# A change to a kernel

A Trainium2 kernel in raw Bass. Each change is traced through the code before it is run; then its result is given, and at the end why.

## The inputs

From the reference program:

~~~python
kernel_name = 'mk_adaln_ffn_d1_seqx_r2_bef02c'
_drawn_inputs = setup_inputs
def setup_inputs(seed: int=0):
    np.random.seed(seed)
    _w = jnp.asarray
    def _rec_inputs():
        import jax
        import jax.numpy as jnp
        _rk = jax.random.key(seed)
        x = -0.000125 + 0.9999 * jax.random.normal(jax.random.fold_in(_rk, 1), (8, 512, 2048), jnp.float32)
        _lenS = 512 - jax.random.randint(jax.random.fold_in(_rk, 7), (8,), 0, max(1, 512 // 4) + 1, jnp.int32)
        _lenS2 = 512 - jax.random.randint(jax.random.fold_in(_rk, 8), (8,), 0, max(1, 512 // 4) + 1, jnp.int32)
        itok_B_3_7 = jax.random.randint(jax.random.fold_in(_rk, 11), (8,), 3, 8, jnp.int32)
        return (x, itok_B_3_7)
    x, itok_B_3_7 = _rec_inputs()
    def _L0_cond_setup():
        import jax, jax.numpy as jnp
        import numpy as np
        RANK = 16
        ALPHA = 16.0
        SCALING = ALPHA / RANK
        N_ADAPTERS = 8
        IN_F = 2048
        OUT_F = 2048
        BATCH = 4
        SEQ = 1024
        key = jax.random.key(seed)
        kx, ka, kb, ki = jax.random.split(key, 4)
        x = jax.random.normal(kx, (BATCH, SEQ, IN_F), dtype=jnp.float32)
        A = jax.random.normal(ka, (N_ADAPTERS, OUT_F, RANK), dtype=jnp.float32) * 0.02
        B = jax.random.normal(kb, (N_ADAPTERS, RANK, IN_F), dtype=jnp.float32) * 0.02
        adapter_ids = jax.random.randint(ki, (BATCH,), 0, N_ADAPTERS, dtype=jnp.int32)
        return {'x': x, 'A': A, 'B': B, 'adapter_ids': adapter_ids}
    _L0_cond_all = _L0_cond_setup()
    _L0_cond_in = {k: v for k, v in _L0_cond_all.items() if k in ('A', 'B')}
    del _L0_cond_all
    def _L0_ffn_setup():
        import jax, jax.numpy as jnp
        import numpy as np
        TOP_K = 2
        SCALING = 32.0 / 64.0
        key = jax.random.key(seed)
        ks = jax.random.split(key, 6)
        Bsz, S, Din, Dout, R, E = (4, 1024, 2048, 2048, 64, 16)
        x = jax.random.normal(ks[0], (Bsz, S, Din), dtype=jnp.float32)
        base_w = jax.random.normal(ks[1], (Dout, Din), dtype=jnp.float32) * 0.02
        base_b = jax.random.normal(ks[2], (Dout,), dtype=jnp.float32) * 0.02
        A = jax.random.normal(ks[3], (R, Din), dtype=jnp.float32) * (1.0 / np.sqrt(Din))
        B = jax.random.normal(ks[4], (E, Dout, R), dtype=jnp.float32) * 0.02
        router_w = jax.random.normal(ks[5], (E, Din), dtype=jnp.float32) * 0.02
        return {'x': x, 'base_w': base_w, 'base_b': base_b, 'A': A, 'B': B, 'router_w': router_w}
    _L0_ffn_all = _L0_ffn_setup()
    _L0_ffn_in = {k: v for k, v in _L0_ffn_all.items() if k in ('base_w', 'base_b', 'A', 'B', 'router_w')}
    del _L0_ffn_all
    return {'x': x, 'itok_B_3_7': itok_B_3_7, 'L0_cond_A': _L0_cond_in['A'], 'L0_cond_B': _L0_cond_in['B'], 'L0_ffn_base_w': _L0_ffn_in['base_w'], 'L0_ffn_base_b': _L0_ffn_in['base_b'], 'L0_ffn_A': _L0_ffn_in['A'], 'L0_ffn_B': _L0_ffn_in['B'], 'L0_ffn_router_w': _L0_ffn_in['router_w']}
def setup_inputs(seed=0):
    import zlib
    import numpy as np
    out = dict(_drawn_inputs(seed))
    spreads = {}
    factors = {'L0_ffn_base_b': 2.768, 'L0_ffn_A': 8.0, 'L0_ffn_B': 8.0, 'L0_ffn_router_w': 8.0}
    for name, (base, spread) in spreads.items():
        noise = np.random.default_rng([zlib.crc32(name.encode()), seed]).standard_normal(out[name].shape)
        drawn = base * np.exp(spread * noise) if base else spread * noise
        out[name] = jnp.asarray(drawn.astype(out[name].dtype))
    for name, factor in factors.items():
        out[name] = (out[name] * factor).astype(out[name].dtype)
    return out
~~~

## The kernel

This version passes the check below. Parts that the changes do not touch are left out, as marked.

~~~python
from contextlib import ExitStack
import concourse.bass as bass
from concourse import mybir
F32 = mybir.dt.float32
F32R = mybir.dt.float32r
I32 = mybir.dt.int32
U32 = mybir.dt.uint32
ALU = mybir.AluOpType
ACT = mybir.ActivationFunctionType
AX = mybir.AxisListType
P = 128
BANK = 512
RING = 8
XRING = 8
def adaln_ffn(nc, x, itok, cond_A, cond_B, base_w, base_b, ffn_A, ffn_B, router_w, out):
    NB, T, D = x.shape
    NAD, _, RK = cond_A.shape
    E, O, R = ffn_B.shape
    NT = T // P
    NC = D // BANK
    KD = D // P
    KC = KD // NC
    OC = O // BANK
    EH = E // 2
    NP = E // 2
    MT = OC * NT
    assert T == BANK and NB * RK == P and NAD * RK == P and 2 * R == P and EH * RK == P and D == O
    W_GROUPS = O // (NT * P)
    PIECES = 2 * W_GROUPS
    NW = PIECES * KD
    TB_R, TB = 2 * RK, 3 * RK
    SQ = 32
    RS = (R + E + SQ - 1) // SQ
    NQ = P // SQ
    BK = 2 * RK
    ET = BANK // P
    EG = 4
    GROUPS = E // EG * OC
    PER_C = E // EG
    WB = 4
    WN = BANK // 2
# ... lines 42 to 50 left out
    with ExitStack() as ctx:
        def sb(name, shape, dt=F32):
            return ctx.enter_context(nc.sbuf_tensor(name, shape, dt))
        def sem(name):
            return ctx.enter_context(nc.semaphore(name))
        def f32(ap):
            return ap.bitcast(F32)
        g_dram = nc.dram_tensor("g_hilo", (2, P, O), F32, kind="Internal").ap()
# ... lines 59 to 62 left out
        with (nc.sbuf_tensor("early", [P, 2, RING, WN], F32) as early,
              nc.sbuf_tensor("early_u", [P, 2, 2, EG, ET * R], F32) as early_u):
# ... lines 65 to 71 left out
        xT = sb("xT", [P, XRING, T])
# ... lines 73 to 76 left out
        bxp = tmp[:, 0, :]
        bx = sb("bx", [P, T])
        ident = sb("ident", [P, P])
        spread = sb("spread", [P, 2, P], F32R)
# ... lines 81 to 87 left out
        ssum = sb("ssum", [P, NT])
        rs = sb("rs", [P, NT])
        top = sb("top", [P, NT, 8])
        xh = xT[:, :, :].rearrange("p a (h m) -> p (a h) m", h=2)
        sel = xT[:, 0, 0:NT * 2 * E].rearrange("p (t k e) -> p t k e", t=NT, k=2)
        comb = xT[:, 1, 0:NT * E].rearrange("p (t e) -> p t e", t=NT)
        wt2 = xT[:, 1, 128:128 + 2 * NT].rearrange("p (t k) -> p t k", t=NT)
        topf = xT[:, 1, 256:256 + 2 * NT].rearrange("p (t k) -> p t k", t=NT)
        topi = xT[:, 1, 384:384 + 8 * NT].bitcast(U32).rearrange("p (t k) -> p t k", t=NT)
        combk = xT[:, 2:4, :].rearrange("p a (t e k) -> p (a t) e k", e=E, k=RK)
        flat = bexpT[:, :, :, :].rearrange("p c a o -> p (c a o)")
        def carve(at, n):
            return flat[:, at:at + n]
        conda_q = carve(0, D).rearrange("p (n f) -> p n f", n=NAD)
# ... lines 102 to 111 left out
        BR = O // P
# ... lines 113 to 116 left out
        ps = ctx.enter_context(nc.psum_tensor("ps", [P, 8, BANK], F32))
        HB, ACC, MISC, BXB = 2, 4, 6, 7
# ... lines 119 to 135 left out
        s_xe, s_bxq = sem("x_transposed"), sem("bx_products")
        s_bxhi, s_bxlo = sem("bx_partial_hi"), sem("bx_partial_lo")
        s_bxp, s_lg, s_rep, s_bx = sem("bx_partial"), sem("logits"), sem("bx_spread"), sem("bx_copied")
        s_lm, s_exp, s_comb, s_ct = sem("logits_minus_max"), sem("exp"), sem("comb"), sem("comb_transposed")
# ... lines 140 to 145 left out
        DVE_PER_FRONT = 17
        def need(eng, s, v):
            if v > 0:
                eng.wait_ge(s, v)
        class Batch:
            def __init__(self, n):
                self.n, self.half, self.q = n, n // 2, n % 2
        def batches(step):
            for n in range(NB):
                step(Batch(n), Batch(n + 1) if n + 1 < NB else None)
        def is_last(f):
            return f.n + 1 >= NB
        X_AT = {82 + 3 * j // 2: j for j in range(KD)}
        BX_AFTER = {90: 4, 101: 8}
        SLOT_AT = {103: 8, 106: 9, 109: 10, 112: 11, 115: 12, 119: 13, 123: 14}
        SLOT_LAG = 4
        GA_AFTER, SEL_AFTER = 42, 62
        BT_AT, FA_AT, GA_AT, SEL_AT = 24, 36, 56, 72
        H_AFTER = 122
        E_AT = {30: 0, 50: 1, 62: 2, 74: 3, 82: 4, 88: 5, 92: 6, 99: 7, 107: 8, 116: 9}
        E_LATE = {0: 10, 1: 11, 2: 12, 3: 13, 5: 14, 6: 15}
        E_SLOT = (0, 1, 2, 4, 3, 0, 1, 2, 0, 1, 3, 4, 5, 6, 0, 1)
        E_LOAD_AT = {31: 3, 32: 4, 51: 5, 62: 6, 63: 7, 89: 8, 93: 9, 102: 10, 103: 11, 106: 12, 110: 13, 117: 14, 120: 15}
        PIECE_AT, X0_AT = {26: 5, 51: 6, 64: 7}, 32
        GLO_AT = 40
        XRES_AT, XQ_AT = {81: 0, 97: 1, 112: 2, 119: 3}, 108
        EB = 0
        WIDE_FROM = 2 * NT
        def e_bank(g):
            return EB if g >= len(E_AT) or g % 2 else HB
        def e_where(g):
            return g // PER_C, g % 2, g // 2 % 2
        def e_users(g):
            return [k for k in range(g) if E_SLOT[k] == E_SLOT[g]]
# ... lines 180 to 191 left out
        def load_small(eng, qs):
            for q in qs:
                eng.dma_start(ffna_q[q * SQ:(q + 1) * SQ, 0:R // SQ, :], ffna_v[q]).then_inc(s_small, 16)
                eng.dma_start(ffna_q[q * SQ:q * SQ + E, R // SQ, :], router_w[:, q * BANK:(q + 1) * BANK])\
                   .then_inc(s_small, 16)
        def load_cond_b(eng, qs):
            for q in qs:
                eng.dma_start(condb_q[q * SQ:(q + 1) * SQ], condb_v[q]).then_inc(s_condb, 16)
        T_FIRST = {m: (2 * m, 2 * m + 1) for m in range(8)}
        T_AHEAD = {12: (0,), 13: (1,), 14: (2,), 15: (3, 4)}
        T_AT = {0: (5, 6), 1: (7,), 4: (8, 9), 5: (10, 11), 6: (12, 13), 7: (14, 15)}
        REFILL_AT = {4: 0, 8: 1}
        def bx_before(m):
            return {4: range(0, KD), 8: range(KD, 2 * KD)}.get(m, ())
        def ring_place(f, j):
            return (j + KD // 2) % KD if f.n > 1 else j
        H_LO_AT = 1
        BXP_AT = 8
        SPREAD_AT, MAX_AT, EXP_AT, TOP_AT, COMB_AT, COMBK_AT = 9, 9, 9, 10, 11, 12
        REP_AT, CT_AT = 10, 13
        UP_AT = {13: 0, 14: 1}
        def load_xquad(eng, b, g, qs):
            for q in qs:
                eng.dma_start(xquad[q * SQ:(q + 1) * SQ, g], x_q[b, g, q]).then_inc(s_xquad[g], 16)
        def load_x0(eng, qs):
            for q in qs:
                eng.dma_start(xquad0[q * SQ:(q + 1) * SQ], x_0[q]).then_inc(s_x0[q // 2], 16)
        def load_w(eng, n, qs):
            need(eng, s_wt, (n - WB + 1) * KD)
            for q in qs:
                eng.dma_start(w_in[n % WB][q * SQ:(q + 1) * SQ], w_q[n, q]).then_inc(s_load[q // 2][n % WB], 16)
        def load_xres(eng, b, c):
            eng.dma_start(xres[:, :, c * BANK:(c + 1) * BANK],
                          x_v[b, :, :, c * BANK:(c + 1) * BANK]).then_inc(s_xres[c], 16)
        def load_first_xres(eng, k, h):
            eng.wait_ge(s_wt, (5 + k % 2) * KD)
            half = slice(h * (P // 2), (h + 1) * (P // 2))
            ts, cols = slice(k % 2 * 2, k % 2 * 2 + 2), slice(k // 2 * 2 * BANK, (k // 2 + 1) * 2 * BANK)
            eng.dma_start(xres[half, ts, cols], x_v[0, half, ts, cols]).then_inc(s_xres[k], 16)
        def xquad_free(eng, f, g):
            eng.wait_ge(s_xe, (2 * f.n + g + 1) * KD)
        def load_cond_a(eng, h):
            half = slice(h * (P // 2), (h + 1) * (P // 2))
            eng.dma_start(conda_q[half], condA_q[half]).then_inc(s_conda, 16)
        def tile_bank(n, m):
            return (ACC, ACC + 1)[m % 2] if n * MT + m < WIDE_FROM else (ACC, ACC + 1, EB, EB + 1)[m % 4]
        def adapter(eng, b):
            return eng.value_load(tok[0:1, b:b + 1], min_val=0, max_val=NAD - 1)
        block = ctx.enter_context(nc.Block())
        @block.sync
        def _(sp):
            def store_g(g):
                sp.wait_ge(s_glo, g + 1)
                sp.dma_start(g_dram[:, :, g * BANK:(g + 1) * BANK].rearrange("l p o -> p l o"),
                             g_out[g]).then_inc(s_gst[g], 16)
# ... lines 247 to 305 left out
            def step(b, f):
                for c in range(OC):
                    if f is None and c == OC - 1:
                        for t in range(NT):
                            sp.wait_ge(s_out, b.n * MT + NT * c + t + 1)
                            sp.dma_start(out_v[b.n, :, t, c * BANK:(c + 1) * BANK],
                                         xres[:, t, c * BANK:(c + 1) * BANK]).then_inc(s_store[c], 16)
                        continue
                    if f is not None and c < 2 and not is_last(f):
                        xquad_free(sp, f, c)
                        load_xquad(sp, f.n + 1, c, range(0, NQ // 2))
                    sp.wait_ge(s_out, b.n * MT + NT * (c + 1))
                    sp.dma_start(out_v[b.n, :, :, c * BANK:(c + 1) * BANK],
                                 xres[:, :, c * BANK:(c + 1) * BANK]).then_inc(s_store[c], 16)
                    if f is None:
                        continue
                    load_gm(f.n, c)
                    if c > 0:
                        reload(b, f, c - 1)
                if f is not None:
                    reload(b, f, OC - 1)
            def reload(b, f, c):
                sp.wait_ge(s_store[c], b.n * 16 + 16)
                load_xres(sp, f.n, c)
# ... lines 330 to 333 left out
        def _(pool):
            pool.memset(ffna_q[:, R // SQ, :], 0.0).then_inc(s_const, 1)
            pool.wait_ge(s_const, 1)
            pool.memset(ident[:, :], 0.0).then_inc(s_idn, 1)
            pool.wait_ge(s_idn, 1)
            pool.affine_select(out=ident[:, :], in_=ident[:, :], compare_op=ALU.not_equal, fill=1.0, base=0,
                               pattern=[[-1, P]], channel_multiplier=1).then_inc(s_idn, 1)
            fills = [(f32(gm_r[64:P, :]), 0.0), (table[:, :, :], 0.0), (f32(sbx_r[64:P, :, :]), 1.0)]
            pool.wait_ge(s_idn, 2)
            for n, (where, value) in enumerate(fills):
                pool.memset(where, value).then_inc(s_const, 1)
                pool.wait_ge(s_const, n + 2)
            pool.iota(iota_e[:, :], [[1, E]], base=0, channel_multiplier=0,
                      allow_small_or_imprecise_dtypes=True).then_inc(s_iota, 1)
            pool.wait_ge(s_iota, 1)
            pool.wait_ge(s_tok, 16)
            ids = [adapter(pool, b) for b in range(NB)]
            pool.wait_ge(s_bias, 16)
            pool.tensor_copy(bias_n[:, 1, :].bitcast(F32R), bias_n[:, 0, :]).then_inc(s_biashi, 1)
            pool.wait_ge(s_biashi, 1)
            pool.tensor_tensor(bias_n[:, 2, :].bitcast(F32R), bias_n[:, 0, :], bias_n[:, 1, :], ALU.subtract)\
                .then_inc(s_biaslo, 1)
            pool.wait_ge(s_bT, KC)
            pool.wait_ge(s_biaslo, 1)
            for b in range(NB):
                pool.tensor_copy(bT[:, :, b // 2, b % 2 * RK:(b % 2 + 1) * RK],
                                 bT_all[:, :, bass.ds(ids[b], 1), :].rearrange("p j n k -> p j (n k)"))\
                    .then_inc(s_bsel, 1)
            def front(f):
                pool.wait_ge(s_table, 4)
                need(pool, s_h, (f.n - 1) * 2 * OC)
                need(pool, s_lg, f.n - 1)
                pool.tensor_copy(cur[:, f.q, :], table[:, f.n, :]).then_inc(s_cur, 1)
                pool.wait_ge(s_cur, f.n + 1)
                pool.wait_ge(s_sbhi, f.n + 1)
                pool.tensor_tensor(sbx_r[32:64, f.q, :], bx[32:64, :], f32(sbx_r[32:64, f.q, :]), ALU.subtract)\
                    .then_inc(s_sblo, 1)
                pool.wait_ge(s_sblo, f.n + 1)
                if f.n == 0:
                    pool.wait_ge(s_ef, max(g for g in range(GROUPS) if E_SLOT[g] == 2) + 1)
                for h in range(2):
                    pool.wait_ge(s_uhi, f.n * 2 + h + 1)
                    pool.tensor_tensor(u_r[:, f.q, 1, h, :], tmp[:, h, :], f32(u_r[:, f.q, 0, h, :]),
                                       ALU.subtract).then_inc(s_ulo, 1)
            pool.wait_ge(s_biaslo, 1)
            front(Batch(0))
            def step(b, f):
                if f is not None:
                    front(f)
            batches(step)
        @block.scalar
        def _(act):
            def copy(dst, src):
                return act.activation(dst, src, ACT.Copy)
# ... lines 388 to 402 left out
            def copy_experts(g):
                act.wait_ge(s_ef, g + 1)
                for at, there, count in ((0, s_a, NB), (0, s_bT, KC), (1, s_fat, 2), (1, s_sm, 1),
                                         (2, s_xe, 2 * KD)):
                    if g == PER_C * at:
                        act.wait_ge(there, count)
                c, q, i = e_where(g)
                src = ps[:, e_bank(g):e_bank(g) + 2, :].rearrange("p b o -> p (b o)")\
                    .rearrange("p (a h m) -> p a m h", a=EG, h=2)
                dst = bexpT[q * R:(q + 1) * R, c, i * EG:(i + 1) * EG, :].rearrange("r a (m h l) -> r l a m h", h=2, l=2)
                for l in range(2):
                    ins = copy(dst[:, l], src[l * R:(l + 1) * R])
                ins.then_inc(s_ec, 1)
            def last_g_hi():
                g = W_GROUPS - 1
                act.wait_ge(s_wmm, NW)
                act.wait_ge(s_ulo, 2)
                copy(g_out[g][:, 0, :].bitcast(F32R), ps[:, ACC + g % 2, :]).then_inc(s_ghi, 1)
            def h_hi(b, c):
                for h in range(2):
                    act.wait_ge(s_h, (b.n * OC + c) * 2 + h + 1)
                    if h == 0:
                        need(act, s_acc, (b.n * OC + c - 1) * NT)
                    copy(h_r[:, c % 2, 0, h, :], ps[:, HB + h, :]).then_inc(s_hhi, 1)
            def slot(f, m, refill=True):
                if refill and m in REFILL_AT and not is_last(f):
                    xquad_free(act, f, REFILL_AT[m])
                    load_xquad(act, f.n + 1, REFILL_AT[m], range(NQ // 2, NQ))
                if m == BXP_AT:
                    act.wait_ge(s_bxq, (f.n + 1) * 2 * KD)
                    if f.n < 2:
                        act.wait_ge(s_gst[2 * f.n + 1], 16)
                    need(act, s_ulo, f.n * 2)
                    copy(bxp, ps[:, BXB, :]).then_inc(s_bxp, 1)
                    need(act, s_rep, f.n)
                    copy(bxs_r[:, 0, :], ps[:, BXB, :]).then_inc(s_bxhi, 1)
                if m == EXP_AT:
                    act.wait_ge(s_lm, f.n + 1)
                    act.activation(ex[:, :, :], ex[:, :, :], ACT.Exp).then_inc(s_exp, 1)
                if m == REP_AT:
                    act.wait_ge(s_rep, f.n + 1)
                    need(act, s_up, f.n * 2)
                    need(act, s_sblo, f.n)
                    copy(bx[:, :], ps[:, BXB, :]).then_inc(s_bx, 1)
                    act.wait_ge(s_bx, f.n + 1)
                    need(act, s_acc, (f.n - 1) * MT)
                    copy(sbx_r[0:64, f.q, :], bx[0:64, :]).then_inc(s_sbhi, 1)
                if m == COMBK_AT:
                    act.wait_ge(s_comb, f.n + 1)
                    for a in range(2):
                        copy(combk[:, 2 * a:2 * a + 2].rearrange("p t e k -> p (t e) k"),
                             comb[:, 2 * a:2 * a + 2].rearrange("p t e -> p (t e)").unsqueeze(2)
                             .to_broadcast([P, 2 * E, RK])).then_inc(s_combk, 1)
                if m in UP_AT:
                    h = UP_AT[m]
                    act.wait_ge(s_up, f.n * 2 + h + 1)
                    if f.n == 1:
                        act.wait_ge(s_ef, GROUPS)
                    copy(u_r[:, f.q, 0, h, :], tmp[:, h, :]).then_inc(s_uhi, 1)
            first = Batch(0)
            for n in range(NW):
# ... lines 464 to 474 left out
                if n in E_AT:
                    copy_experts(E_AT[n])
                if n in SLOT_AT:
                    if SLOT_AT[n] in UP_AT:
                        act.wait_ge(s_gst[2], 16)
                    slot(first, SLOT_AT[n], False)
            act.wait_ge(s_wmm, NW)
            h_hi(first, 0)
            last_g_hi()
            act.wait_ge(s_wt, NW)
            load_xquad(act, 1, 1, (2, 3))
            def step(b, f):
                for c in range(OC):
                    for t in range(NT):
                        if t == H_LO_AT:
                            if c < OC - 1:
                                h_hi(b, c + 1)
                            elif f is not None:
                                h_hi(f, 0)
                        if b.n == 0 and c * NT + t in E_LATE:
                            copy_experts(E_LATE[c * NT + t])
                        if f is not None:
                            slot(f, c * NT + t)
            batches(step)
        @block.vector
        def _(dve):
# ... lines 501 to 511 left out
            def take_a():
                dve.wait_ge(s_conda, 32)
                for b in range(NB):
                    dve.tensor_copy(a_t[:, :, b * RK:(b + 1) * RK],
                                    conda_q[:, bass.ds(ids[b], 1), :].rearrange("p n (r k) -> p (n r) k", k=RK))\
                       .then_inc(s_a, 1)
            def ffna_transposes():
                dve.wait_ge(s_small, 2 * NQ * 16)
                by_r = ffna_q.rearrange("p t (l r) -> p r t l", l=SQ)
                to_r = ffnaT.rearrange("p r (t l) -> p r t l", l=SQ)
                for h in range(2):
                    part = slice(h * KD // 2, (h + 1) * KD // 2)
                    dve.transpose(to_r[:, part], by_r[:, part]).then_inc(s_fat, 1)
# ... lines 525 to 534 left out
            def b_transposes():
                dve.wait_ge(s_condb, 16 * NQ)
                for i in range(KC):
                    dve.transpose(bT_all[:, 4 * i:4 * i + 4, :, :].rearrange("p j n k -> p j (n k)")
                                  .rearrange("p j (t l) -> p j t l", l=SQ),
                                  condb_q[:, :, i * P:(i + 1) * P].rearrange("p t (j l) -> p j t l", l=SQ))\
                       .then_inc(s_bT, 1)
# ... lines 542 to 557 left out
            def take_g(g):
                dve.wait_ge(s_wmm, (g + 1) * 2 * KD)
                if g >= 2:
                    dve.wait_ge(s_gst[g - 2], 16)
                dve.tensor_copy(g_out[g][:, 0, :].bitcast(F32R), ps[:, ACC + g % 2, :]).then_inc(s_ghi, 1)
                g_lo(g)
            def g_lo(g):
                dve.wait_ge(s_ghi, g + 1)
                dve.tensor_tensor(g_out[g][:, 1, :].bitcast(F32R), ps[:, ACC + g % 2, :], g_out[g][:, 0, :],
                                  ALU.subtract).then_inc(s_glo, 1)
            def h_lo(b, c):
                for h in range(2):
                    dve.wait_ge(s_hhi, (b.n * OC + c) * 2 + h + 1)
                    dve.tensor_tensor(h_r[:, c % 2, 1, h, :], ps[:, HB + h, :], f32(h_r[:, c % 2, 0, h, :]),
                                      ALU.subtract).then_inc(s_hlo, 1)
            def x_transpose(f, k):
                g, j = k // KD, k % KD
                place = ring_place(f, j)
                cols = slice(j * SQ, (j + 1) * SQ)
                if f.n == 0:
                    src = xquad0[:, g * KD // 2:(g + 1) * KD // 2, cols]
                    if k == 0:
                        for half in range(2):
                            dve.wait_ge(s_x0[half], NQ // 2 * 16)
                else:
                    src = xquad[:, g, :, cols]
                    if j == 0:
                        dve.wait_ge(s_xquad[g], f.n * NQ * 16)
                if g == 0 and place == 0:
                    need(dve, s_ct, f.n * 2)
                if f.n < 2 and g == 0 and j in (KD // 2, 3 * KD // 4):
                    dve.wait_ge(s_ef, [e for e in range(GROUPS) if E_SLOT[e] == j // 4 + 1][f.n] + 1)
                need(dve, s_bxq, f.n * 2 * KD + (0 if f.n == 2 and g == 0 else k - KD + 1))
                dve.transpose(xh[:, place, :].rearrange("p (t l) -> p t l", l=SQ), src).then_inc(s_xe, 1)
            def slot(f, m, x_too=True):
                base = f.n * DVE_PER_FRONT
                at = {MAX_AT: 0, TOP_AT: 1, COMB_AT: 10}.get(m, 0)
                count = [at]
                def link(ins):
                    count[0] += 1
                    return ins.then_inc(s_dve, 1)
                def after(n=None):
                    dve.wait_ge(s_dve, base + (count[0] if n is None else n))
                def wide(ap):
                    return ap.unsqueeze(2).to_broadcast([P, NT, E])
                for j in (T_FIRST if f.n == 1 else T_AT).get(m, ()) if x_too else ():
                    x_transpose(f, 2 * j)
                    x_transpose(f, 2 * j + 1)
                if m == MAX_AT:
                    dve.wait_ge(s_bxp, f.n + 1)
                    dve.wait_ge(s_bxhi, f.n + 1)
                    dve.tensor_tensor(bxs_r[:, 1, :], bxp, f32(bxs_r[:, 0, :]), ALU.subtract).then_inc(s_bxlo, 1)
                    dve.wait_ge(s_lg, f.n + 1)
                    lg = ps[:, MISC, 0:NT * E].rearrange("p (t e) -> p t e", t=NT)
                    link(dve.tensor_reduce(mx[:, :], lg, AX.X, ALU.max))
                    after()
                    dve.tensor_tensor(ex[:, :, :], lg, wide(mx[:, :]), ALU.subtract).then_inc(s_lm, 1)
                if m == TOP_AT:
                    dve.wait_ge(s_exp, f.n + 1)
                    link(dve.tensor_reduce(ssum[:, :], ex[:, :, :], AX.X, ALU.add))
                    after()
# ... lines 619 to 630 left out
                            link(ins)
                    link(dve.scalar_tensor_tensor(out=rs[:, :], in0=top[:, :, 0], scalar=1e-6, in1=top[:, :, 1],
                                                  op0=ALU.add, op1=ALU.add))
                if m == COMB_AT:
                    after()
                    link(dve.reciprocal(ssum[:, :], rs[:, :]))
                    link(dve.tensor_copy(topf[:, :, :], topi[:, :, 0:2]))
# ... lines 638 to 645 left out
                        link(dve.tensor_tensor(sel[:, :, k, :], sel[:, :, k, :], wide(wt2[:, :, k]), ALU.mult))
                    after()
                    dve.tensor_tensor(comb[:, :, :], sel[:, :, 0, :], sel[:, :, 1, :], ALU.add).then_inc(s_comb, 1)
                if m in UP_AT:
                    h = UP_AT[m]
                    dve.wait_ge(s_ct, f.n * 2 + h + 1)
                    dve.wait_ge(s_bx, f.n + 1)
                    need(dve, s_ulo, f.n * 2 - 2 + h + 1)
# ... lines 654 to 656 left out
            for n in range(NW):
# ... lines 658 to 674 left out
                if n >= GLO_AT and n % (2 * KD) == GLO_AT % (2 * KD):
                    take_g(n // (2 * KD) - 1)
                if n - SLOT_LAG in SLOT_AT:
                    slot(first, SLOT_AT[n - SLOT_LAG], False)
            h_lo(first, 0)
            g_lo(W_GROUPS - 1)
            def step(b, f):
                for c in range(OC):
                    for t in range(NT):
                        m = c * NT + t
                        if t == H_LO_AT:
                            if c < OC - 1:
                                h_lo(b, c + 1)
                            elif f is not None:
                                h_lo(f, 0)
                        if f is not None and m == MT - 1:
                            slot(f, m)
                        dve.wait_ge(s_acc, b.n * MT + m + 1)
                        if b.n == 0 and m % 2 == 0:
                            dve.wait_ge(s_xres[c // 2 * 2 + t // 2], 32)
                        elif t == 0:
                            dve.wait_ge(s_xres[c], b.n * 16 + 32)
                        xs = xres[:, t, c * BANK:(c + 1) * BANK]
                        dve.tensor_tensor(xs, ps[:, tile_bank(b.n, m), :], xs, ALU.add).then_inc(s_out, 1)
                        if f is not None and m < MT - 1:
                            slot(f, m)
                        if b.n + 2 < NB:
                            for j in T_AHEAD.get(m, ()):
                                x_transpose(Batch(b.n + 2), 2 * j)
                                x_transpose(Batch(b.n + 2), 2 * j + 1)
            batches(step)
        @block.tensor
        def _(pe):
            pe.wait_ge(s_idn, 2)
            def flip(bank, at, src, n=P):
                return pe.transpose(ps[:, bank, at:at + n], src, ident[0:n, 0:n])
            def w_product(n):
# ... lines 712 to 719 left out
            def expert_flips(g):
                pe.wait_ge(s_ein[E_SLOT[g]], 32 * (len(e_users(g)) + 1))
                need(pe, s_ec, g - 1 if g < len(E_AT) else g)
                for k in range(2 * EG):
                    ins = flip(e_bank(g) + k // 4, k % 4 * P, e_in[E_SLOT[g]][:, k // 2, k % 2 * P:(k % 2 + 1) * P])
                ins.then_inc(s_ef, 1)
            def ga_products():
                pe.wait_ge(s_fat, 2)
                for s in range(KD):
                    ins = pe.matmul(ps[0:R + E, MISC, 0:P], ffnaT[:, s, 0:R + E], a_t[:, s, :], start=(s == 0),
                                    stop=(s == KD - 1))
                ins.then_inc(s_sm, 1)
            def sel_products():
                pe.wait_ge(s_grs, 1)
                for b in range(NB):
                    ins = pe.matmul(ps[:, MISC, P + b * E:P + (b + 1) * E], grT[:, b].rearrange("e g k -> e (g k)"),
                                    ident[0:E, 0:E], start=True, stop=True)
                ins.then_inc(s_sel, 1)
            def h_products(b, c):
                pe.wait_ge(s_cur, b.n + 1)
                if b.n == 0:
                    pe.wait_ge(s_ec, max(PER_C * (c + 1), len(E_AT) - 1))
                for h in range(2):
                    need(pe, s_hlo, (b.n * OC + c - 1) * 2 + h + 1)
                    for j in range(4):
                        ins = pe.matmul(ps[32 * j:32 * j + 32, HB + h, :], cur[:, b.q, 0:2 * RK],
                                        bexpT[:, c, 4 * h + j, :], start=True, stop=True)
                    ins.then_inc(s_h, 1)
            def tile_products(b, c, t):
                m = c * NT + t
                acc = ps[:, tile_bank(b.n, m), :]
                if b.n == 0 and m == 0:
                    pe.wait_ge(s_biasrow, 32)
                if m == 0:
                    pe.wait_ge(s_ulo, b.n * 2 + 2)
                    pe.wait_ge(s_sblo, b.n + 1)
                if t == 0:
                    pe.wait_ge(s_gm[c], b.n * 64 + 64)
                    pe.wait_ge(s_hlo, (b.n * OC + c) * 2 + 2)
                if b.n == 0 and m == 1:
                    pe.wait_ge(s_glo, W_GROUPS)
                if b.n * MT + m < WIDE_FROM + 2:
                    need(pe, s_out, b.n * MT + m - 1)
                else:
                    pe.wait_ge(s_out, b.n * MT + m - 3)
                if b.n == 0 and m == WIDE_FROM + 2:
                    pe.wait_ge(s_ec, GROUPS)
                tok_t = slice(t * P, (t + 1) * P)
                for h in range(2):
                    hi, lo = h_r[:, c % 2, 0, h, :], h_r[:, c % 2, 1, h, :]
                    pe.matmul(acc, u_r[:, b.q, 0, h, tok_t], hi, start=(h == 0), stop=False)
                    pe.matmul(acc, u_r[:, b.q, 0, h, tok_t], lo, start=False, stop=False)
                    pe.matmul(acc, u_r[:, b.q, 1, h, tok_t], hi, start=False, stop=False)
                pe.matmul(acc, sbx_r[:, b.q, tok_t], gm_r[:, c * BANK:(c + 1) * BANK], start=False, stop=True)\
                  .then_inc(s_acc, 1)
            def bx_products(f, m):
                for k in bx_before(m):
                    g, j = k // KD, k % KD
                    if k == 0:
                        need(pe, s_up, f.n * 2)
                        pe.wait_ge(s_bsel, NB)
                    pe.wait_ge(s_xe, f.n * 2 * KD + k + 1)
                    at = j % NQ * SQ
                    pe.matmul(ps[at:at + BK, BXB, g * (T // 2):(g + 1) * (T // 2)], bT[:, j, f.half, :],
                              xh[:, ring_place(f, j), :], start=(j < NQ), stop=(j >= KD - NQ)).then_inc(s_bxq, 1)
            def slot(f, m):
                if m == SPREAD_AT:
                    pe.wait_ge(s_bxp, f.n + 1)
                    pe.wait_ge(s_cur, f.n + 1)
                    for t in range(NT):
                        ins = pe.matmul(ps[:, MISC, t * E:(t + 1) * E], bxp[:, t * P:(t + 1) * P],
                                        cur[:, f.q, TB_R:TB_R + E], start=True, stop=True)
                    ins.then_inc(s_lg, 1)
                if m == REP_AT:
                    pe.wait_ge(s_bxhi, f.n + 1)
                    pe.wait_ge(s_bxlo, f.n + 1)
                    pe.matmul(ps[:, BXB, :], spread[:, f.q, :], bxs_r[:, 0, :], start=True, stop=False)
                    pe.matmul(ps[:, BXB, :], spread[:, f.q, :], bxs_r[:, 1, :], start=False, stop=True)\
                      .then_inc(s_rep, 1)
                if m == CT_AT:
                    pe.wait_ge(s_combk, f.n * 2 + 2)
                    for h in range(2):
                        if h == 1:
                            pe.wait_ge(s_bx, f.n + 1)
                        for t in range(NT):
                            w = combk[:, t, h * EH:(h + 1) * EH, :].rearrange("p e k -> p (e k)")
                            ins = flip((MISC, BXB)[h], t * P, w)
                        ins.then_inc(s_ct, 1)
# ... lines 808 to 823 left out
            def step(b, f):
                for c in range(OC):
                    if c < OC - 1:
                        h_products(b, c + 1)
                    elif f is not None:
                        h_products(f, 0)
                    for t in range(NT):
                        if f is not None:
                            bx_products(f, c * NT + t)
                        tile_products(b, c, t)
                        if b.n == 0 and c * NT + t in E_LATE:
                            expert_flips(E_LATE[c * NT + t])
                        if f is not None:
                            slot(f, c * NT + t)
            batches(step)
_INS = ["x", "itok_B_3_7", "L0_cond_A", "L0_cond_B", "L0_ffn_base_w", "L0_ffn_base_b", "L0_ffn_A", "L0_ffn_B",
        "L0_ffn_router_w"]
def kernel(**inputs):
# ... lines 842 to 846 left out
    for name in _INS:
        a = np.ascontiguousarray(inputs[name])
        arrays[f"in_{name}"] = a
        args.append(nc.dram_tensor(f"in_{name}", a.shape, mybir.dt.from_np(a.dtype), kind="ExternalInput").ap())
    shape = inputs["x"].shape
    args.append(nc.dram_tensor("out_0", shape, F32, kind="ExternalOutput").ap())
# ... lines 853 to 856 left out
~~~

## The check

Each version is built for the chip and then run in the instruction-level simulator with its race detector on. The run must end, and the outputs must be finite and agree with the reference within bounds. A version can fail by a data race, a semaphore race, a deadlock, NaN or inf, wrong values, a read of memory that it has not written, or a refusal by the build. The simulator fills memory that was never written with NaN and refuses most reads of bytes that still belong to an earlier tile.

## Change 1, to the kernel above

~~~diff
--- before.py
+++ after.py
@@ -1,3 +1,4 @@
+from collections import namedtuple
 from contextlib import ExitStack
 import concourse.bass as bass
 from concourse import mybir
@@ -88,13 +89,14 @@
         ssum = sb("ssum", [P, NT])
         rs = sb("rs", [P, NT])
         top = sb("top", [P, NT, 8])
+        router = sb("router", [P, 4, T])
         xh = xT[:, :, :].rearrange("p a (h m) -> p (a h) m", h=2)
-        sel = xT[:, 0, 0:NT * 2 * E].rearrange("p (t k e) -> p t k e", t=NT, k=2)
-        comb = xT[:, 1, 0:NT * E].rearrange("p (t e) -> p t e", t=NT)
-        wt2 = xT[:, 1, 128:128 + 2 * NT].rearrange("p (t k) -> p t k", t=NT)
-        topf = xT[:, 1, 256:256 + 2 * NT].rearrange("p (t k) -> p t k", t=NT)
-        topi = xT[:, 1, 384:384 + 8 * NT].bitcast(U32).rearrange("p (t k) -> p t k", t=NT)
-        combk = xT[:, 2:4, :].rearrange("p a (t e k) -> p (a t) e k", e=E, k=RK)
+        sel = router[:, 0, 0:NT * 2 * E].rearrange("p (t k e) -> p t k e", t=NT, k=2)
+        comb = router[:, 1, 0:NT * E].rearrange("p (t e) -> p t e", t=NT)
+        wt2 = router[:, 1, 128:128 + 2 * NT].rearrange("p (t k) -> p t k", t=NT)
+        topf = router[:, 1, 256:256 + 2 * NT].rearrange("p (t k) -> p t k", t=NT)
+        topi = router[:, 1, 384:384 + 8 * NT].bitcast(U32).rearrange("p (t k) -> p t k", t=NT)
+        combk = router[:, 2:4, :].rearrange("p a (t e k) -> p (a t) e k", e=E, k=RK)
         flat = bexpT[:, :, :, :].rearrange("p c a o -> p (c a o)")
         def carve(at, n):
             return flat[:, at:at + n]
@@ -156,7 +158,7 @@
         def is_last(f):
             return f.n + 1 >= NB
         X_AT = {82 + 3 * j // 2: j for j in range(KD)}
-        BX_AFTER = {90: 4, 101: 8}
+        BX_AFTER = {90: (0, KD), 101: (KD, 2 * KD)}
         SLOT_AT = {103: 8, 106: 9, 109: 10, 112: 11, 115: 12, 119: 13, 123: 14}
         SLOT_LAG = 4
         GA_AFTER, SEL_AFTER = 42, 62
@@ -197,19 +199,41 @@
         def load_cond_b(eng, qs):
             for q in qs:
                 eng.dma_start(condb_q[q * SQ:(q + 1) * SQ], condb_v[q]).then_inc(s_condb, 16)
-        T_FIRST = {m: (2 * m, 2 * m + 1) for m in range(8)}
-        T_AHEAD = {12: (0,), 13: (1,), 14: (2,), 15: (3, 4)}
-        T_AT = {0: (5, 6), 1: (7,), 4: (8, 9), 5: (10, 11), 6: (12, 13), 7: (14, 15)}
-        REFILL_AT = {4: 0, 8: 1}
-        def bx_before(m):
-            return {4: range(0, KD), 8: range(KD, 2 * KD)}.get(m, ())
-        def ring_place(f, j):
-            return (j + KD // 2) % KD if f.n > 1 else j
+        LATE_AT = MT // 4
+        X_GROUPS = (11, 22)
+        def x_transposes(b, m):
+            if b == 0:
+                return [(1 if m < 8 else 2, k % (2 * KD)) for k in range(4 * m, 4 * m + 4) if m < 12]
+            if b == 1 and m < 6:
+                return [(2, k) for k in range(KD + (0, 3, 6, 9, 12, 14)[m], KD + (3, 6, 9, 12, 14, 16)[m])]
+            if b == 1:
+                per, at = (2, 2 * (m - 6)) if m < 12 else (3, 12 + 3 * (m - 12))
+                return [(3, k) for k in range(at, at + per)]
+            if m < LATE_AT:
+                return [(b + 1, 2 * KD - 2 * LATE_AT + 2 * m + i) for i in range(2)]
+            return [(b + 2, 2 * (m - LATE_AT) + i) for i in range(2)]
+        def bx_groups(b, m):
+            a, e = X_GROUPS
+            if b == 0:
+                groups = {4: (1, (0, KD)), 8: (1, (KD, 2 * KD))}
+            elif b == 1:
+                groups = {0: (2, (0, KD)), 6: (2, (KD, 2 * KD)), 12: (3, (0, a))}
+            else:
+                groups = {0: (b + 1, (a, e)), 4: (b + 1, (e, 2 * KD)), 12: (b + 2, (0, a))}
+            return [groups[m]] if m in groups else []
+        def refills(b, m):
+            if b == 0:
+                return {4: [(2, 0)], 8: [(2, 1)]}.get(m, [])
+            return {0: [(3, 0)] if b == 1 else [], 4: [(b + 2, 1)], 12: [(b + 3, 0)]}.get(m, [])
+        def present(wanted):
+            return [p for p in wanted if p[0] < NB]
         H_LO_AT = 1
-        BXP_AT = 8
-        SPREAD_AT, MAX_AT, EXP_AT, TOP_AT, COMB_AT, COMBK_AT = 9, 9, 9, 10, 11, 12
-        REP_AT, CT_AT = 10, 13
-        UP_AT = {13: 0, 14: 1}
+        Steps = namedtuple("Steps", "bxp bx_lo logits peak exp spread top comb comb_k flips u")
+        FIRST_STEPS = Steps(8, 9, 9, 9, 9, 10, 10, 11, 12, 13, {13: (0,), 14: (1,)})
+        SECOND_STEPS = Steps(6, 6, 7, 7, 7, 7, 8, 9, 10, 11, {11: (0, 1)})
+        LATER_STEPS = Steps(4, 5, 7, 7, 7, 7, 8, 9, 10, 11, {11: (0, 1)})
+        def steps_of(f):
+            return (FIRST_STEPS, FIRST_STEPS, SECOND_STEPS, LATER_STEPS)[min(f.n, 3)]
         def load_xquad(eng, b, g, qs):
             for q in qs:
                 eng.dma_start(xquad[q * SQ:(q + 1) * SQ, g], x_q[b, g, q]).then_inc(s_xquad[g], 16)
@@ -228,8 +252,8 @@
             half = slice(h * (P // 2), (h + 1) * (P // 2))
             ts, cols = slice(k % 2 * 2, k % 2 * 2 + 2), slice(k // 2 * 2 * BANK, (k // 2 + 1) * 2 * BANK)
             eng.dma_start(xres[half, ts, cols], x_v[0, half, ts, cols]).then_inc(s_xres[k], 16)
-        def xquad_free(eng, f, g):
-            eng.wait_ge(s_xe, (2 * f.n + g + 1) * KD)
+        def xquad_free(eng, n, g):
+            eng.wait_ge(s_xe, (2 * n - 1 + g) * KD)
         def load_cond_a(eng, h):
             half = slice(h * (P // 2), (h + 1) * (P // 2))
             eng.dma_start(conda_q[half], condA_q[half]).then_inc(s_conda, 16)
@@ -311,9 +335,9 @@
                             sp.dma_start(out_v[b.n, :, t, c * BANK:(c + 1) * BANK],
                                          xres[:, t, c * BANK:(c + 1) * BANK]).then_inc(s_store[c], 16)
                         continue
-                    if f is not None and c < 2 and not is_last(f):
-                        xquad_free(sp, f, c)
-                        load_xquad(sp, f.n + 1, c, range(0, NQ // 2))
+                    for n, g in present(refills(b.n, c * NT)):
+                        xquad_free(sp, n, g)
+                        load_xquad(sp, n, g, range(0, NQ // 2))
                     sp.wait_ge(s_out, b.n * MT + NT * (c + 1))
                     sp.dma_start(out_v[b.n, :, :, c * BANK:(c + 1) * BANK],
                                  xres[:, :, c * BANK:(c + 1) * BANK]).then_inc(s_store[c], 16)
@@ -424,11 +448,9 @@
                     if h == 0:
                         need(act, s_acc, (b.n * OC + c - 1) * NT)
                     copy(h_r[:, c % 2, 0, h, :], ps[:, HB + h, :]).then_inc(s_hhi, 1)
-            def slot(f, m, refill=True):
-                if refill and m in REFILL_AT and not is_last(f):
-                    xquad_free(act, f, REFILL_AT[m])
-                    load_xquad(act, f.n + 1, REFILL_AT[m], range(NQ // 2, NQ))
-                if m == BXP_AT:
+            def slot(f, m):
+                at = steps_of(f)
+                if m == at.bxp:
                     act.wait_ge(s_bxq, (f.n + 1) * 2 * KD)
                     if f.n < 2:
                         act.wait_ge(s_gst[2 * f.n + 1], 16)
@@ -436,10 +458,10 @@
                     copy(bxp, ps[:, BXB, :]).then_inc(s_bxp, 1)
                     need(act, s_rep, f.n)
                     copy(bxs_r[:, 0, :], ps[:, BXB, :]).then_inc(s_bxhi, 1)
-                if m == EXP_AT:
+                if m == at.exp:
                     act.wait_ge(s_lm, f.n + 1)
                     act.activation(ex[:, :, :], ex[:, :, :], ACT.Exp).then_inc(s_exp, 1)
-                if m == REP_AT:
+                if m == at.spread:
                     act.wait_ge(s_rep, f.n + 1)
                     need(act, s_up, f.n * 2)
                     need(act, s_sblo, f.n)
@@ -447,14 +469,13 @@
                     act.wait_ge(s_bx, f.n + 1)
                     need(act, s_acc, (f.n - 1) * MT)
                     copy(sbx_r[0:64, f.q, :], bx[0:64, :]).then_inc(s_sbhi, 1)
-                if m == COMBK_AT:
+                if m == at.comb_k:
                     act.wait_ge(s_comb, f.n + 1)
                     for a in range(2):
                         copy(combk[:, 2 * a:2 * a + 2].rearrange("p t e k -> p (t e) k"),
                              comb[:, 2 * a:2 * a + 2].rearrange("p t e -> p (t e)").unsqueeze(2)
                              .to_broadcast([P, 2 * E, RK])).then_inc(s_combk, 1)
-                if m in UP_AT:
-                    h = UP_AT[m]
+                for h in at.u.get(m, ()):
                     act.wait_ge(s_up, f.n * 2 + h + 1)
                     if f.n == 1:
                         act.wait_ge(s_ef, GROUPS)
@@ -475,9 +496,9 @@
                 if n in E_AT:
                     copy_experts(E_AT[n])
                 if n in SLOT_AT:
-                    if SLOT_AT[n] in UP_AT:
+                    if SLOT_AT[n] in FIRST_STEPS.u:
                         act.wait_ge(s_gst[2], 16)
-                    slot(first, SLOT_AT[n], False)
+                    slot(first, SLOT_AT[n])
             act.wait_ge(s_wmm, NW)
             h_hi(first, 0)
             last_g_hi()
@@ -493,6 +514,9 @@
                                 h_hi(f, 0)
                         if b.n == 0 and c * NT + t in E_LATE:
                             copy_experts(E_LATE[c * NT + t])
+                        for n, g in present(refills(b.n, c * NT + t)):
+                            xquad_free(act, n, g)
+                            load_xquad(act, n, g, range(NQ // 2, NQ))
                         if f is not None:
                             slot(f, c * NT + t)
             batches(step)
@@ -572,7 +596,6 @@
                                       ALU.subtract).then_inc(s_hlo, 1)
             def x_transpose(f, k):
                 g, j = k // KD, k % KD
-                place = ring_place(f, j)
                 cols = slice(j * SQ, (j + 1) * SQ)
                 if f.n == 0:
                     src = xquad0[:, g * KD // 2:(g + 1) * KD // 2, cols]
@@ -583,16 +606,14 @@
                     src = xquad[:, g, :, cols]
                     if j == 0:
                         dve.wait_ge(s_xquad[g], f.n * NQ * 16)
-                if g == 0 and place == 0:
-                    need(dve, s_ct, f.n * 2)
                 if f.n < 2 and g == 0 and j in (KD // 2, 3 * KD // 4):
                     dve.wait_ge(s_ef, [e for e in range(GROUPS) if E_SLOT[e] == j // 4 + 1][f.n] + 1)
-                need(dve, s_bxq, f.n * 2 * KD + (0 if f.n == 2 and g == 0 else k - KD + 1))
-                dve.transpose(xh[:, place, :].rearrange("p (t l) -> p t l", l=SQ), src).then_inc(s_xe, 1)
-            def slot(f, m, x_too=True):
+                need(dve, s_bxq, f.n * 2 * KD + k - KD + 1)
+                dve.transpose(xh[:, j, :].rearrange("p (t l) -> p t l", l=SQ), src).then_inc(s_xe, 1)
+            def slot(f, m):
                 base = f.n * DVE_PER_FRONT
-                at = {MAX_AT: 0, TOP_AT: 1, COMB_AT: 10}.get(m, 0)
-                count = [at]
+                at = steps_of(f)
+                count = [{at.top: 1, at.comb: 10}.get(m, 0)]
                 def link(ins):
                     count[0] += 1
                     return ins.then_inc(s_dve, 1)
@@ -600,19 +621,17 @@
                     dve.wait_ge(s_dve, base + (count[0] if n is None else n))
                 def wide(ap):
                     return ap.unsqueeze(2).to_broadcast([P, NT, E])
-                for j in (T_FIRST if f.n == 1 else T_AT).get(m, ()) if x_too else ():
-                    x_transpose(f, 2 * j)
-                    x_transpose(f, 2 * j + 1)
-                if m == MAX_AT:
+                if m == at.bx_lo:
                     dve.wait_ge(s_bxp, f.n + 1)
                     dve.wait_ge(s_bxhi, f.n + 1)
                     dve.tensor_tensor(bxs_r[:, 1, :], bxp, f32(bxs_r[:, 0, :]), ALU.subtract).then_inc(s_bxlo, 1)
+                if m == at.peak:
                     dve.wait_ge(s_lg, f.n + 1)
                     lg = ps[:, MISC, 0:NT * E].rearrange("p (t e) -> p t e", t=NT)
                     link(dve.tensor_reduce(mx[:, :], lg, AX.X, ALU.max))
                     after()
                     dve.tensor_tensor(ex[:, :, :], lg, wide(mx[:, :]), ALU.subtract).then_inc(s_lm, 1)
-                if m == TOP_AT:
+                if m == at.top:
                     dve.wait_ge(s_exp, f.n + 1)
                     link(dve.tensor_reduce(ssum[:, :], ex[:, :, :], AX.X, ALU.add))
                     after()
@@ -631,7 +650,7 @@
                             link(ins)
                     link(dve.scalar_tensor_tensor(out=rs[:, :], in0=top[:, :, 0], scalar=1e-6, in1=top[:, :, 1],
                                                   op0=ALU.add, op1=ALU.add))
-                if m == COMB_AT:
+                if m == at.comb:
                     after()
                     link(dve.reciprocal(ssum[:, :], rs[:, :]))
                     link(dve.tensor_copy(topf[:, :, :], topi[:, :, 0:2]))
@@ -646,8 +665,7 @@
                         link(dve.tensor_tensor(sel[:, :, k, :], sel[:, :, k, :], wide(wt2[:, :, k]), ALU.mult))
                     after()
                     dve.tensor_tensor(comb[:, :, :], sel[:, :, 0, :], sel[:, :, 1, :], ALU.add).then_inc(s_comb, 1)
-                if m in UP_AT:
-                    h = UP_AT[m]
+                for h in at.u.get(m, ()):
                     dve.wait_ge(s_ct, f.n * 2 + h + 1)
                     dve.wait_ge(s_bx, f.n + 1)
                     need(dve, s_ulo, f.n * 2 - 2 + h + 1)
@@ -675,7 +693,7 @@
                 if n >= GLO_AT and n % (2 * KD) == GLO_AT % (2 * KD):
                     take_g(n // (2 * KD) - 1)
                 if n - SLOT_LAG in SLOT_AT:
-                    slot(first, SLOT_AT[n - SLOT_LAG], False)
+                    slot(first, SLOT_AT[n - SLOT_LAG])
             h_lo(first, 0)
             g_lo(W_GROUPS - 1)
             def step(b, f):
@@ -687,8 +705,6 @@
                                 h_lo(b, c + 1)
                             elif f is not None:
                                 h_lo(f, 0)
-                        if f is not None and m == MT - 1:
-                            slot(f, m)
                         dve.wait_ge(s_acc, b.n * MT + m + 1)
                         if b.n == 0 and m % 2 == 0:
                             dve.wait_ge(s_xres[c // 2 * 2 + t // 2], 32)
@@ -696,12 +712,10 @@
                             dve.wait_ge(s_xres[c], b.n * 16 + 32)
                         xs = xres[:, t, c * BANK:(c + 1) * BANK]
                         dve.tensor_tensor(xs, ps[:, tile_bank(b.n, m), :], xs, ALU.add).then_inc(s_out, 1)
-                        if f is not None and m < MT - 1:
+                        if f is not None:
                             slot(f, m)
-                        if b.n + 2 < NB:
-                            for j in T_AHEAD.get(m, ()):
-                                x_transpose(Batch(b.n + 2), 2 * j)
-                                x_transpose(Batch(b.n + 2), 2 * j + 1)
+                        for n, k in present(x_transposes(b.n, m)):
+                            x_transpose(Batch(n), k)
             batches(step)
         @block.tensor
         def _(pe):
@@ -772,8 +786,8 @@
                     pe.matmul(acc, u_r[:, b.q, 1, h, tok_t], hi, start=False, stop=False)
                 pe.matmul(acc, sbx_r[:, b.q, tok_t], gm_r[:, c * BANK:(c + 1) * BANK], start=False, stop=True)\
                   .then_inc(s_acc, 1)
-            def bx_products(f, m):
-                for k in bx_before(m):
+            def bx_products(f, span):
+                for k in range(*span):
                     g, j = k // KD, k % KD
                     if k == 0:
                         need(pe, s_up, f.n * 2)
@@ -781,22 +795,23 @@
                     pe.wait_ge(s_xe, f.n * 2 * KD + k + 1)
                     at = j % NQ * SQ
                     pe.matmul(ps[at:at + BK, BXB, g * (T // 2):(g + 1) * (T // 2)], bT[:, j, f.half, :],
-                              xh[:, ring_place(f, j), :], start=(j < NQ), stop=(j >= KD - NQ)).then_inc(s_bxq, 1)
+                              xh[:, j, :], start=(j < NQ), stop=(j >= KD - NQ)).then_inc(s_bxq, 1)
             def slot(f, m):
-                if m == SPREAD_AT:
+                at = steps_of(f)
+                if m == at.logits:
                     pe.wait_ge(s_bxp, f.n + 1)
                     pe.wait_ge(s_cur, f.n + 1)
                     for t in range(NT):
                         ins = pe.matmul(ps[:, MISC, t * E:(t + 1) * E], bxp[:, t * P:(t + 1) * P],
                                         cur[:, f.q, TB_R:TB_R + E], start=True, stop=True)
                     ins.then_inc(s_lg, 1)
-                if m == REP_AT:
+                if m == at.spread:
                     pe.wait_ge(s_bxhi, f.n + 1)
                     pe.wait_ge(s_bxlo, f.n + 1)
                     pe.matmul(ps[:, BXB, :], spread[:, f.q, :], bxs_r[:, 0, :], start=True, stop=False)
                     pe.matmul(ps[:, BXB, :], spread[:, f.q, :], bxs_r[:, 1, :], start=False, stop=True)\
                       .then_inc(s_rep, 1)
-                if m == CT_AT:
+                if m == at.flips:
                     pe.wait_ge(s_combk, f.n * 2 + 2)
                     for h in range(2):
                         if h == 1:
@@ -828,8 +843,8 @@
                     elif f is not None:
                         h_products(f, 0)
                     for t in range(NT):
-                        if f is not None:
-                            bx_products(f, c * NT + t)
+                        for n, span in present(bx_groups(b.n, c * NT + t)):
+                            bx_products(Batch(n), span)
                         tile_products(b, c, t)
                         if b.n == 0 and c * NT + t in E_LATE:
                             expert_flips(E_LATE[c * NT + t])
~~~

### Trace

1. The hunks in order.
 - Import of `namedtuple`.
 - New SBUF tensor `router` [P,4,T] fp32, 8192 bytes per partition; `sel`, `comb`, `wt2`, `topf`, `topi`, `combk` move from `xT` to it.
 - `BX_AFTER` now holds (start, end) pairs.
 - Tables replaced by `x_transposes`, `bx_groups`, `refills`, `present` and per-front `Steps`.
 - `xquad_free` takes the batch to be loaded.
 - SP and ACT refills follow `refills`.
 - ACT, DVE and PE slots read `steps_of(f)`.
 - `x_transpose` drops `ring_place` and the `s_ct` wait; the `s_bxq` wait becomes uniform.
 - The DVE slot at m = 15 moves after the add; transposes come last.
 - PE `bx_products` takes a span.

2. Constants: NB=8, T=512, D=2048, RK=16, E=16, R=64, NT=4, OC=4, KD=16, MT=16. LATE_AT=4. `xh` has 16 places of 256 columns.

3. Coverage of `x_transposes`. Batch 0: m 0..7 yields (1, 0..31). For m 8..11, k from 32 to 47 is taken mod 32, so (2, 0..15). Batch 1: m 0..5 yields (2, 16..31); m 6..11 yields (3, 0..11); m 12..15 yields (3, 12..23). Batch 2: m<4 yields (3, 24+2m..), so 24..31; m 4..15 yields (4, 0..23). Steady state repeats this. Batch 6 finishes x7; its (8, ...) entries and batch 7's are dropped by `present`. Each batch is transposed exactly once, in order, so `s_xe` counts hold.

4. Coverage of `bx_groups`. Batch 0: front 1 in two halves at m 4 and 8. Batch 1: front 2 at 0 and 6, then (3, 0..10) at 12. Batch 2: (3, 11..21) at 0, (3, 22..31) at 4, (4, 0..10) at 12. The last are at batch 6, m 0 and 4, for front 7. All k are covered in order.

5. Does the ring wait protect xh? Transpose k of batch n writes place k%16 and waits for `s_bxq` ≥ 32n+k-15. The place's previous user is global product 32n+k-16, counted at 32n+k-15. Exact. `s_bxq` rises only on PE, whose matmuls complete in order. The router no longer uses xT, so the `s_ct` wait has no other reader to guard there. Prologue aliases remain: `s_ef` for batches 0 and 1 is kept, at j 8 and 12.

6. Router buffers without the s_ct wait: who orders front n+1's `sel`, `topi`, `topf`, `wt2`, `comb`, `combk` against front n? `comb` is read by ACT's combk copies, then PE flips, counted in `s_ct`; DVE's UP step of front n waits `s_ct` ≥ 2n+2 before front n+1's MAX. So DVE writes of comb and sel are after combk was read. ACT writes combk after `s_comb` ≥ n+2, which DVE raised after that `s_ct` wait. Closed. DVE-to-DVE hazards across fronts pass through `s_dve` and `s_comb`: the `s_ct` wait follows `s_comb`, which follows the final comb add's read of sel. `wt2` and `topf` readers complete before `after()` leading to comb. Closed.

7. Is any uninitialised read opened by the separate buffer? sel, comb, wt2, topf, topi and combk are each written by the router chain before reading; some writers are in the omitted TOP/COMB lines, which use these names unchanged.

8. SBUF growth of 8 KiB: bytes from visible names cannot be totalled, since the allocations in lines 65-87 are partly left out. Visible: bexpT is P×4×8×128 fp32 = 16 KiB, xres 32 KiB, xT 16 KiB, xquad at [2,16 blocks..] large. The total cannot be formed, so no failure follows from it.

9. `s_dve` counts. The slot sets 1 at top and 10 at comb, else 0; peak links one op. In FIRST_STEPS, `bx_lo` and `peak` share m=9, as before. SECOND and LATER separate them; bx_lo links nothing. DVE_PER_FRONT stays 17: 1+9+7. Equal.

10. DVE deadlock test in batch 0. After the add at m=0, DVE runs x1 k 0..3; `s_bxq` ≥ 32+k-15 needs front 0's products, done in the prologue. Up to m=3, k 0..15 needs at most 32. At m=4, k=16 needs 33: PE issues x1's first half before tile 4, waiting `s_xe` ≥ 48, reached after DVE's m=3. Good. DVE at m=4 first waits for tile 4, which follows the group on PE. At m=7, k=31 needs 48. PE m=8 takes 16..31. DVE m=8: x2 k=0 needs 49: x1's product 16, issued at PE m=8 before tile 8. Good. m=11 finishes x2 k=15, needing 64.

11. Data for x2 quadrant 0: SP refill (2,0) at b=0, c=1 waits `s_xe` ≥ (3+0)·16 = 48: batch 0's 32 plus x1's g=0. Correct, since `xquad` g=0 held x1. (2,1) waits 64. SP at c=1 comes after `s_out` ≥ 4 and store of c=0, `load_gm`, and the order stays as before. ACT issues its half at m=4, before `slot`. DVE uses it at m=8. `s_xquad[0]` ≥ 2·64: x1 and x2 loads of four each. Load (3,0) may not overlap an unfinished wait: it follows x2's transposes of g=0, which followed the count of 128. Closed.

12. Refills later: b=1 m=0 (3,0) waits (5)·16=80: x2's g=0 done at batch 0. m=4 (3,1) waits 96: x2's last transpose is at DVE b=1 m=5. SP's c=1 wait stands before its `s_out` 4-tile store; ACT's wait at m=4 blocks ACT until DVE m=5. DVE's m=4,5 needs: slot of front 2 at those m is empty (bxp 6); DVE m=5 precedes with the add on tile 5. Does PE reach tile 5 without ACT? h_products(b, c=2) is issued before tiles of c=1, needing `s_hlo` for h of c=0; tile 4 needs `s_hlo` for c=1, made at ACT t=1 of c=0. Yes. DVE at m=5 first runs `h_lo(b,2)` at t==1 — and that waits `s_hhi` for c=2, made by ACT at m=5, after ACT's m=4 refill wait.

13. That is a suspicion of a cycle: ACT m=4 waits `s_xe` ≥ 96. By DVE's order at b=1: k's at m=0 are 16..18, m=1 19..21, m=2 22..24, m=3 25..27, m=4 28,29, m=5 30,31. 14. Count at that point: after m=4 `s_xe` is 32 (x0) + 32 (x1) + 30 (x2 k 0..29) = 94. The last two, k=30 and 31, are issued only in DVE's m=5 pass, after the add, from `KD + (…14)[5]` to `KD + (…16)[5]`. No other line calls for x2 k=30 or 31, since batch 0's contribution to x2 ends at k=15. The prologue counts x0's 32 only, as PE's `f.n * 2 * KD + k + 1` needs.

15. DVE's m=5 pass is c=1, t=1=`H_LO_AT`, so it begins with `h_lo(b, c + 1)` = h_lo(1, 2), waiting `s_hhi` ≥ (1·4+2)·2+1 = 13. ACT's increments so far: 2 for batch 0's c=0, 8 during batch 0's step, 2 for h(1,1) at m=1, giving 12. Numbers 13 and 14 come from ACT's `h_hi(b, 2)` at m=5. ACT reaches m=5 only past m=4's `xquad_free(act, 3, 1)`, which waits `(2*3 - 1 + 1) * 16` = 96.

16. Can anything break the circle? ACT holds at 96 with 94 reached. DVE holds at 13 with 12 reached. ACT's and DVE's queues are strict FIFO according to the Trainium skill, and a wait on the stream holds what follows. `s_hhi` is raised only in ACT's `h_hi`, `s_xe` only in DVE's `x_transpose`. `present` keeps (3,1) because 3 < 8. The cycle closes on every schedule. SP's same wait at c=1 is a bystander.

17. Remaining places, briefly. In batch 2, m=4 (4,1) waits 128 = x3 complete, and DVE finishes x3 at m=3; no cycle there. (b+3,0) at m=12, b=2: (5,0) waits 144, x4's k=15, issued at DVE b=2 m=11. Good. At b=1 m=12, (4,0) waits 112, x3's k=15: k=12..14 come at m=12 and k=15 at m=13. ACT at m=12 would again hold for DVE's m=13, which starts with `h_lo(f,0)` needing ACT's m=13. That is a second cycle of the same form, later.

18. Weighing: step 16's cycle is reached in batch 1 at tile 4, after batch 0 runs through. Before it, ring, router and counters close, and no race was found in the printed lines. SBUF space cannot be totalled and stays a lesser risk, as a build refusal would come earlier. The forecast is a hang, ACT on `s_xe` 96 against DVE on `s_hhi` 13.

Verdict before the run: it deadlocks (chance of passing: 4 in 100).

### Result

The version deadlocked.

~~~text
DeadlockException: Deadlock detected!
simulate(): machine quiescent with 47 timeline(s) still parked — deadlock:
  core 0 I-1967: parked on SemWait { wait: SyncWait { sync_type: semaphore, id: 181, ant_name: Some("h_hi"), wait_mode: sem_ge_imm, wait_value: Some(13), wait_reg: None }, receive_overhead_ns: 7 }
  core 0 I-207: parked on SemWait { wait: SyncWait { sync_type: semaphore, id: 162, ant_name: Some("x_transposed"), wait_mode: sem_ge_imm, wait_value: Some(96), wait_reg: None }, receive_overhead_ns: 0 }
  core 0 I-3875: parked on SemWait { wait: SyncWait { sync_type: semaphore, id: 162, ant_name: Some("x_transposed"), wait_mode: sem_ge_imm, wait_value: Some(95), wait_reg: None }, receive_overhead_ns: 29 }
[cut]
~~~

## Trying a fix

Steps 12 to 17 found it. `h_hi` 13 is DVE's `h_lo(1, 2)`; `x_transposed` 96 is the refill (3, 1); 95 is PE's product k=30 of batch 2. The message is cut. Step 17's second circle, refill (4, 0) waiting for 112, needs mending too.

~~~diff
--- before.py
+++ after.py
@@ -225,5 +225,7 @@
             if b == 0:
                 return {4: [(2, 0)], 8: [(2, 1)]}.get(m, [])
-            return {0: [(3, 0)] if b == 1 else [], 4: [(b + 2, 1)], 12: [(b + 3, 0)]}.get(m, [])
+            if b == 1:
+                return {0: [(3, 0)], 8: [(3, 1)]}.get(m, [])
+            return {0: [(4, 0)] if b == 2 else [], 4: [(b + 2, 1)], 12: [(b + 3, 0)]}.get(m, [])
         def present(wanted):
             return [p for p in wanted if p[0] < NB]
~~~

Refill (3, 1) at m=8 finds 96 reached by DVE's m=5 and still precedes its first use at m=13. Refill (4, 0) at batch 2's m=0 finds 112 reached by batch 1's m=13 and precedes its use at m=4. Both places are multiples of NT, so SP issues its halves. Each load keeps its order and count. The remaining risk is a race in the new front timing that the hang hid. Chance of passing: 85 in 100.

The patched version passed the check.

The run confirms that both circles are gone and that no race showed in the front timing the hang had hidden. The two moved refills were not tested apart, and the patched version was not run on a chip. The patch cures the fault. It gives up some of the lead with which (3, 1) and (4, 0) are loaded; every other part of the change stays.

## Why change 1 failed

The case turns on two in-order streams: a wait may stand before an engine's next increment only if the engine that fulfils it needs no such increment first. The order comes from the code, plus the Trainium skill's statement that ScalarE and VectorE queues are strict FIFO. In the original kernel ACT's g=1 refill stood at m=8, after the m=7 transposes. A chip would hang as well; not run.

The trace in hindsight. The forecast before the run was right, and steps 13 to 16 decided it.

Step 8 is false in "bexpT is P×4×8×128 fp32 = 16 KiB": the `(m h l)` dimension is 128·2·2 = 512, so it is 64 KiB. The build went through, which settles the space doubt.

Step 9's count "1+9+7" rested on left-out lines. Step 11 says that SP's order stays as before, but the (2, 0) load moved from before the c=0 store to c=1, after it. Step 12 misnames two waits: `h_products(b, 2)` needs `s_hlo` of c=1, not of c=0, and `s_hlo` is raised by DVE's `h_lo`, not by ACT; its answer, that PE reaches tile 5, stands. Step 17's second cycle stands in the printed code. The failing run never reached it, and the patched version does not have it.

To carry over. When a wait is moved earlier in one engine's stream, or the increments it counts are moved later in another's, check that the count is reached before the producing engine waits, directly or through further engines, for an increment that stands after the first wait. Here the count fell two short because the last transposes came after `h_lo` in the next tile.
